# A change to a kernel

A Trainium2 kernel in Tile for eight cores. Each change is traced through the code before it is run; then its result is given, and at the end why.

## The inputs

From the reference program:

~~~python
kernel_name = 'mk_recurrent_d2_jaxref_r8_622134'
~~~

The reference program's inputs, by name, type and shape, before any split over the cores:

~~~text
L0_attn_x: bfloat16 [16, 256, 256]
L0_attn_nu_log: bfloat16 [32]
L0_attn_theta_log: bfloat16 [32]
L0_attn_B_re: bfloat16 [32, 256]
L0_attn_B_im: bfloat16 [32, 256]
L0_attn_C_re: bfloat16 [256, 32]
L0_attn_C_im: bfloat16 [256, 32]
L0_attn_D: bfloat16 [256]
L0_ffn_proj1: bfloat16 [1024, 256]
L0_ffn_proj1_bias: bfloat16 [1024]
L0_ffn_proj2: bfloat16 [256, 1024]
L0_ffn_proj2_bias: bfloat16 [256]
L0_ffn_gate_w: bfloat16 [256, 8]
L1_attn_Wq: bfloat16 [256, 3072]
L1_attn_Wkv_a: bfloat16 [256, 128]
L1_attn_kv_norm_w: bfloat16 [64]
L1_attn_Wkv_b: bfloat16 [64, 4096]
L1_attn_Wo: bfloat16 [2048, 256]
L1_ffn_base_w: bfloat16 [256, 256]
L1_ffn_base_b: bfloat16 [256]
L1_ffn_router_w: bfloat16 [8, 256]
L1_ffn_router_b: bfloat16 [8]
L1_ffn_lora_A: bfloat16 [8, 256, 16]
L1_ffn_lora_B: bfloat16 [8, 16, 256]
~~~

## The kernel

This version passes the check below.

~~~python
import ml_dtypes
import numpy as np
import concourse.bass as bass
import concourse.tile as tile
from concourse import mybir
from concourse.libnrt import PhysicalAddress
from concourse.replica_groups import get_dma_mask_from_physical, logical_to_physical_core_id
F32 = mybir.dt.float32
BF = mybir.dt.bfloat16
ACT = mybir.ActivationFunctionType
ALU = mybir.AluOpType
AX = mybir.AxisListType
MUL, ADD, SUB = ALU.mult, ALU.add, ALU.subtract
PI = float(np.pi)
SCALE = float(1.0 / np.sqrt(192.0))
MAGIC = 12582912.0
C1 = 6.28125
C2 = float(2 * np.pi - 6.28125)
CORES = ("core_a", "core_b", "hbm")
GROUP = [list(range(8))]
def input_shard_spec():
    return {
        "L0_attn_x": (CORES, None, None),
        "L1_attn_Wq": (None, CORES),
        "L1_attn_Wkv_b": (None, CORES),
        "L1_attn_Wo": (CORES, None),
    }
class _InOrder:
    def __init__(self, tc, engine):
        self.tc, self.engine, self.on = tc, engine, False
    def __getattr__(self, name):
        emit = getattr(self.engine, name)
        def call(*args, **kwargs):
            ins = emit(*args, **kwargs)
            if self.on:
                self.tc.keep_in_program_order(ins)
            return ins
        return call
def _consts():
    bf = ml_dtypes.bfloat16
    ident = np.eye(128, dtype=np.float32)
    src = np.array([0] * 32 + [1] * 32 + [0] * 32 + [1] * 32)
    dst = np.array([0] * 32 + [1] * 32 + [1] * 32 + [0] * 32)
    lane = np.arange(128) % 32
    dup = ((src[:, None] == dst[None, :]) & (lane[:, None] == lane[None, :])).astype(np.float32)
    one = np.zeros((128, 128), dtype=np.float32)
    one[0] = 1.0
    freqs = 1.0 / 10000.0 ** (np.arange(0, 64, 2, dtype=np.float32) / np.float32(64.0))
    t = np.arange(256, dtype=np.float32)
    ang = (t[:, None] * freqs[None, :].astype(np.float32)).astype(np.float64)
    cos, sin = np.cos(ang), np.sin(ang)
    cosT = np.concatenate([cos.T] * 4, axis=0)
    sinT = np.concatenate([sin.T, -sin.T] * 2, axis=0)
    first = np.concatenate([ident, dup, one], axis=1).astype(bf)
    trig = np.concatenate([cosT, sinT], axis=1).astype(bf)
    tok = np.stack([np.concatenate([cos, cos], 1), np.concatenate([sin, sin], 1)], axis=1)
    tok = tok.reshape(2, 128, 2, 64).transpose(1, 2, 0, 3).reshape(128, 256).astype(np.float32)
    return first, trig, tok
def kernel(tc, ins, outs):
    nc = tc.nc
    out = outs[0]
    first_np, trig_np, tok_np = _consts()
    first_d = nc.inline_tensor(first_np, name="cfirst")
    trig_d = nc.inline_tensor(trig_np, name="ctrig")
    tok_d = nc.inline_tensor(tok_np, name="ctok")
    V, S, G, T = (_InOrder(tc, e) for e in (nc.vector, nc.scalar, nc.gpsimd, nc.tensor))
    with (
        tc.tile_pool(name="w", bufs=1) as w,
        tc.tile_pool(name="wk", bufs=2) as wk,
        tc.tile_pool(name="ps", bufs=2, space=bass.MemoryType.PSUM) as ps,
    ):
        def sb(shape, dt, name):
            return w.tile(shape, dt, name=name)
        def pa(shape, dt=F32, name="pa"):
            return ps.tile(list(shape), dt, name=name, tag="a", bufs=4)
        def pS(shape, dt=F32, name="pS"):
            return ps.tile(list(shape), dt, name=name, tag="S", bufs=2)
        x = sb([128, 4, 256], BF, "x")
        xv = ins["L0_attn_x"][:].rearrange("b (t p) d -> p (b t) d", p=128)
        cb = sb([128, 384], BF, "cb")
        ident, dup, one = cb[:, 0:128], cb[:, 128:256], cb[:, 256:384]
        vec = sb([10, 128], BF, "vec")
        dummy = sb([128, 1], F32, "dummy")
        V.memset(dummy[:], 0.0)
        heat = sb([128, 512], BF, "heat")
        V.memset(heat[:], 0.0)
        ph = pS((128, 2, 512))
        def warm(n, pin=True):
            for i in range(n):
                ins = T.matmul(ph[:, i % 2, :], heat[:, 0:128], heat[:], start=True, stop=True)
                if pin:
                    tc.keep_in_program_order(ins)
        warm(7, False)
        vec2 = sb([2, 32], BF, "vec2")
        nc.sync.dma_start(x[:, 0:2], xv[:, 0:2])
        nc.scalar.dma_start(cb[:], first_d[:])
        nc.sync.dma_start(vec2[0:1, :], ins["L0_attn_theta_log"][:].unsqueeze(0))
        nc.scalar.dma_start(vec2[1:2, :], ins["L0_attn_nu_log"][:].unsqueeze(0))
        nc.sync.dma_start(x[:, 2:4], xv[:, 2:4])
        S.activation(dummy[:], dummy[:], ACT.Exp)
        p1 = sb([128, 8, 256], BF, "p1")
        nc.sync.dma_start(p1[:], ins["L0_ffn_proj1"][:].rearrange("(t p) e -> p t e", p=128))
        G.dma_start(vec[0:8, :], ins["L0_ffn_proj1_bias"][:].rearrange("(t p) -> t p", p=128))
        G.dma_start(vec[8:10, :], ins["L0_attn_D"][:].rearrange("(t p) -> t p", p=128))
        bb = sb([64, 256], BF, "bb")
        nc.scalar.dma_start(bb[0:32, :], ins["L0_attn_B_re"][:])
        nc.scalar.dma_start(bb[32:64, :], ins["L0_attn_B_im"][:])
        wqs = sb([128, 2, 384], BF, "wqs")
        nc.sync.dma_start(wqs[:], ins["L1_attn_Wq"][:].rearrange("(t p) e -> p t e", p=128))
        kvb = sb([64, 512], BF, "kvb")
        nc.sync.dma_start(kvb[:], ins["L1_attn_Wkv_b"][:])
        wos = sb([128, 2, 256], BF, "wos")
        nc.sync.dma_start(wos[:], ins["L1_attn_Wo"][:].rearrange("(h p) e -> p h e", p=128))
        p2 = sb([128, 2, 1024], BF, "p2")
        nc.sync.dma_start(p2[:], ins["L0_ffn_proj2"][:].rearrange("(t p) h -> p t h", p=128))
        cc = sb([128, 2, 64], BF, "cc")
        nc.sync.dma_start(cc[:, :, 0:32], ins["L0_attn_C_re"][:].rearrange("(t p) n -> p t n", p=128))
        nc.sync.dma_start(cc[:, :, 32:64], ins["L0_attn_C_im"][:].rearrange("(t p) n -> p t n", p=128))
        rows = sb([128, 520], BF, "rows")
        tt = sb([128, 256], F32, "tt")
        G.iota(tt[:], [[1, 256]], base=0, channel_multiplier=0, allow_small_or_imprecise_dtypes=True)
        G.memset(rows[:], 0.0)
        nc.sync.dma_start(rows[0:1, 0:256], ins["L0_ffn_proj2_bias"][:].unsqueeze(0))
        wkva = sb([128, 2, 128], BF, "wkva")
        nc.sync.dma_start(wkva[:], ins["L1_attn_Wkv_a"][:].rearrange("(t p) e -> p t e", p=128))
        tg = sb([128, 2, 256], BF, "tg")
        nc.sync.dma_start(tg[:].rearrange("p c t -> p (c t)"), trig_d[:])
        tok = sb([128, 2, 2, 64], F32, "tok")
        nc.sync.dma_start(tok[:].rearrange("p c t n -> p (c t n)"), tok_d[:])
        kvw = sb([128, 64], BF, "kvw")
        nc.sync.dma_start(kvw[:], ins["L1_attn_kv_norm_w"][:].partition_broadcast(128))
        bw = sb([128, 2, 256], BF, "bw")
        nc.sync.dma_start(bw[:], ins["L1_ffn_base_w"][:].rearrange("(t p) e -> p t e", p=128))
        rw = sb([8, 256], BF, "rw")
        nc.sync.dma_start(rw[:], ins["L1_ffn_router_w"][:])
        nc.sync.dma_start(rows[0:1, 256:512], ins["L1_ffn_base_b"][:].unsqueeze(0))
        nc.sync.dma_start(rows[0:1, 512:520], ins["L1_ffn_router_b"][:].unsqueeze(0))
        la = sb([128, 2, 8, 16], BF, "la")
        for k in range(2):
            nc.sync.dma_start(la[:, k], ins["L1_ffn_lora_A"][:, k * 128:(k + 1) * 128, :].rearrange("e p r -> p e r"))
        lb = sb([128, 256], BF, "lb")
        nc.sync.dma_start(lb[:], ins["L1_ffn_lora_B"][:].rearrange("e r d -> (e r) d"))
        nhalf = sb([128, 2], F32, "nhalf")
        V.memset(nhalf[:], -0.5)
        half = sb([128, 1], F32, "half")
        V.memset(half[:], 0.5)
        off = sb([128, 1], F32, "off")
        V.memset(off[0:64], 0.25)
        V.memset(off[64:128], 0.0)
        sgn = sb([128, 1], F32, "sgn")
        V.memset(sgn[0:96], 1.0)
        V.memset(sgn[96:128], -1.0)
        def transpose_batch(src, dst, nm):
            p = pa([128, 2, 256], BF, nm)
            for k in range(2):
                for i in range(2):
                    T.transpose(p[:, k, i * 128:(i + 1) * 128], src[:, i, k * 128:(k + 1) * 128], ident)
            V.tensor_copy(dst[:], p[:])
        xnT = [sb([128, 2, 256], BF, f"xnT{b}") for b in range(2)]
        p1T = sb([128, 2, 1024], BF, "p1T")
        vT = sb([128, 10], F32, "vT")
        tn = sb([128, 2], F32, "tn")
        vb = sb([128, 8], F32, "vb")
        sm = sb([128, 8], F32, "sm")
        rn = sb([128, 4], F32, "rn")
        trig1 = sb([128, 256], F32, "trig1")
        trig2 = sb([128, 256], F32, "trig2")
        trn = sb([128, 256], F32, "trn")
        rt = sb([128, 256], F32, "rt")
        bT = sb([128, 2, 128], BF, "bT")
        p2T = sb([128, 8, 256], BF, "p2T")
        ccx = sb([128, 2, 128], BF, "ccx")
        cT = sb([128, 256], BF, "cT")
        dD = sb([128, 2, 128], BF, "dD")
        pay = sb([128, 3, 256], BF, "pay")
        wt = sb([128, 8, 768], BF, "wt")
        wka = sb([128, 2, 128], BF, "wka")
        l0n = {}
        xns = [wk.tile([128, 2, 256], BF, name="xn") for b in range(2)]
        for b in range(2):
            l0n[b] = [wk.tile([128, 2, n], F32, name=nm) for nm, n in (("l0st", 6), ("l0mv", 2), ("l0rs", 1))]
        def l0_bn(b, i):
            V.bn_stats(l0n[b][0][:, i, :], x[:, 2 * b + i, :])
        def l0_aggr(b, i):
            V.bn_aggr(l0n[b][1][:, i, :], l0n[b][0][:, i, :])
        def l0_rstd(b):
            st, mv, rs = l0n[b]
            V.tensor_scalar(rs[:, :, 0], mv[:, :, 1], 1e-5, None, ADD)
            G.tensor_tensor(rs[:, :, 0], rs[:, :, 0], nhalf[:], ALU.pow)
        def l0_apply(b, i):
            st, mv, rs = l0n[b]
            V.tensor_scalar(xns[b][:, i, :], x[:, 2 * b + i, :], mv[:, i, 0:1], rs[:, i, 0:1], SUB, MUL)
        def l0_xt(b):
            transpose_batch(xns[b], xnT[b], "xnTp")
        def p1_transpose(k):
            p = pa((128, 1024), BF)
            for h in range(8):
                T.transpose(p[:, h * 128:(h + 1) * 128], p1[:, h, k * 128:(k + 1) * 128], ident)
            if k:
                V.tensor_copy(p1T[:, k, :], p[:])
            else:
                S.copy(p1T[:, k, :], p[:])
        def vec_columns():
            vp = pa((128, 10), BF)
            T.transpose(vp[:], vec[:], ident[0:10, 0:10])
            V.tensor_copy(vT[:], vp[:])
        def gelu_bias():
            V.scalar_tensor_tensor(vb[:], trig2[:, 0:8], 0.0, vT[:, 0:8], MUL, ADD)
        def phase_load():
            vr = sb([2, 4, 32], BF, "vr")
            V.tensor_copy(vr[:], vec2[:].unsqueeze(1).to_broadcast([2, 4, 32]))
            vp = pS((128, 2), BF)
            T.transpose(vp[:], vr[:].rearrange("p a n -> p (a n)"), ident[0:2, 0:2])
            V.tensor_copy(tn[:], vp[:])
            S.activation(sm[:, 3:4], tn[:, 0:1], ACT.Exp)
            S.activation(sm[:, 0:1], tn[:, 1:2], ACT.Exp)
        def phase_step(n):
            if n == 0:
                V.tensor_scalar(rn[:, 0:1], sm[:, 3:4], 1.0 / (2 * PI), None, MUL)
                V.tensor_scalar(sm[:, 1:2], sm[:, 0:1], 1.0, None, ADD)
                S.activation(sm[:, 2:3], sm[:, 1:2], ACT.Exp, scale=-1.0)
                S.activation(dummy[:], sm[:, 2:3], ACT.Sin)
            elif n == 1:
                V.tensor_scalar(rn[:, 1:2], rn[:, 0:1], MAGIC, MAGIC, ADD, SUB)
            elif n == 2:
                V.scalar_tensor_tensor(rn[:, 2:3], rn[:, 1:2], -C1, sm[:, 3:4], MUL, ADD)
            elif n == 3:
                V.scalar_tensor_tensor(rn[:, 3:4], rn[:, 1:2], -C2, rn[:, 2:3], MUL, ADD)
            elif n == 4:
                V.tensor_scalar(sm[:, 4:5], rn[:, 3:4], 1.0 / (2 * PI), None, MUL)
            elif n == 5:
                V.tensor_scalar(trig2[:], tt[:], sm[:, 4:5], off[:], MUL, ADD)
            elif n == 6:
                V.tensor_scalar(trn[:], trig2[:], MAGIC, MAGIC, ADD, SUB)
            else:
                V.tensor_tensor(trig2[:], trig2[:], trn[:], SUB)
                S.activation(trig2[:], trig2[:], ACT.Sin, scale=6.283185)
                S.activation(dummy[:], trig2[:, 0:1], ACT.Gelu)
        def decay_small():
            V.tensor_tensor(sm[:, 5:6], sm[:, 2:3], sm[:, 2:3], MUL)
            V.tensor_scalar(sm[:, 5:6], sm[:, 5:6], -1.0, 1.0, MUL, ADD)
            V.tensor_scalar(sm[:, 5:6], sm[:, 5:6], 0.0, None, ALU.max)
            G.tensor_tensor(sm[:, 5:6], sm[:, 5:6], half[:], ALU.pow)
            G.tensor_scalar(rt[:], tt[:], 0.0, sm[:, 2:3], MUL, ADD)
        def decay_big():
            V.tensor_tensor(sm[:, 6:7], sm[:, 5:6], sgn[:], MUL)
            V.tensor_scalar(trig1[:], trig2[:], sm[:, 6:7], None, MUL)
        def b_transpose():
            p = pa((128, 2, 64), BF)
            for k in range(2):
                T.transpose(p[:, k, :], bb[:, k * 128:(k + 1) * 128], ident[0:64, 0:64])
            V.tensor_copy(bT[:, :, 0:64], p[:])
            V.tensor_copy(bT[:, :, 64:96], p[:, :, 32:64])
            V.tensor_copy(bT[:, :, 96:128], p[:, :, 0:32])
        def p2_transpose(e):
            p = pa((128, 8, 128), BF)
            for h in range(8):
                T.transpose(p[:, h, :], p2[:, e, h * 128:(h + 1) * 128], ident)
            V.tensor_copy(p2T[:, :, e * 128:(e + 1) * 128], p[:])
        def c_transpose():
            G.tensor_copy(ccx[:, :, 0:32], cc[:, :, 0:32])
            G.tensor_scalar(ccx[:, :, 32:64], cc[:, :, 32:64], -1.0, None, MUL)
            G.tensor_scalar(ccx[:, :, 64:96], cc[:, :, 0:32], -1.0, None, MUL)
            G.tensor_scalar(ccx[:, :, 96:128], cc[:, :, 32:64], -1.0, None, MUL)
            p = pa((128, 256), BF)
            for k in range(2):
                T.transpose(p[:, k * 128:(k + 1) * 128], ccx[:, k, :], ident)
            V.tensor_scalar(cT[:], p[:], 0.5, None, MUL)
            for k in range(2):
                G.tensor_scalar(dD[:, k, :], ident, vT[:, 8 + k:9 + k], 0.5, MUL, MUL)
        fold = sb([128, 768], BF, "fold")
        def fold_weights():
            for k in range(2):
                G.tensor_copy(pay[:, 1, k * 128:(k + 1) * 128].rearrange("p (h j i) -> p h j i", h=2, j=2),
                              wqs[:, k, :].rearrange("p (h x) -> p h x", h=2)[:, :, 128:192].rearrange("p h (i j) -> p h j i", j=2))
            p = pa((128, 768), BF)
            for hh in range(2):
                for k in range(2):
                    T.transpose(p[:, hh * 256 + k * 128:hh * 256 + (k + 1) * 128], wqs[:, k, hh * 192:hh * 192 + 128], ident)
            for j in range(4):
                T.transpose(p[:, 512 + j * 64:576 + j * 64], kvb[:, j * 128:(j + 1) * 128], ident[0:64, 0:64])
            V.tensor_copy(fold[:], p[:])
        def fold_send():
            p = pa((128, 2, 256))
            for k in range(2):
                for hh in range(2):
                    T.matmul(p[:, 0, k * 128 + hh * 64:k * 128 + hh * 64 + 64], fold[:, hh * 256 + k * 128:hh * 256 + (k + 1) * 128],
                             fold[:, 512 + 2 * hh * 64:576 + 2 * hh * 64], start=True, stop=True)
            for hh in range(2):
                T.matmul(p[hh * 64:hh * 64 + 64, 1, :], fold[:, 576 + 2 * hh * 64:640 + 2 * hh * 64], wos[:, hh, :], start=True, stop=True)
            l0n["pay"] = p
        def pay_send():
            V.tensor_copy(pay[:, 0:3:2, :], l0n["pay"][:])
            with tc.collective(replica_groups=GROUP, shared_outs=[wt[:]], sems=1) as cx0:
                inc = cx0.remote_dma_broadcast_einops(wt[:], pay[:].rearrange("p a c -> p (a c)"), remote_sem=cx0.sems[0], repeat="R p f -> S p R f")
                cx0.wait_inc(cx0.sems[0], inc, acquire=[wt[:]])
        def l1_wka():
            G.tensor_scalar(kvw8[:], kvw[:], 8.0, None, MUL)
            G.tensor_copy(wka[:, :, 0:64], wkva[:, :, 0:64])
            G.tensor_copy(wka[:, :, 64:128].rearrange("p k (j i) -> p k j i", j=2), wkva[:, :, 64:128].rearrange("p k (i j) -> p k j i", j=2))
        def half_silu(fs):
            ts = [wk.tile([128, 256], F32, name="glt", bufs=4) for f in fs]
            us = [wk.tile([128, 256], F32, name="glu", bufs=6) for f in fs]
            for t, f in zip(ts, fs):
                S.activation(t[:], f, ACT.Tanh, scale=0.5)
            for t, u, f in zip(ts, us, fs):
                V.scalar_tensor_tensor(u[:], t[:], 1.0, f, ADD, MUL)
            return us
        x1 = sb([128, 4, 256], F32, "x1")
        every = [[sb([128, 8, 512], BF, "every0")], [sb([128, 8, 256], BF, f"every1{n}") for n in range(2)]]
        hTs, vvs, xmT, xlT, pps, xms = {}, {}, {}, {}, {}, {}
        def l0_hidden(b, h2):
            if h2 == 0:
                hTs[b] = wk.tile([128, 8, 256], BF, name="hT")
            hT = hTs[b]
            p = pa((128, 2, 256))
            for j in range(2):
                h = 2 * h2 + j
                for k in range(2):
                    T.matmul(p[:, j, :], p1T[:, k, h * 128:(h + 1) * 128], xnT[b][:, k, :], start=k == 0, stop=k == 1)
            for j in range(2):
                h = 2 * h2 + j
                S.activation(hT[:, h, :], p[:, j, :], ACT.Gelu, bias=vb[:, h:h + 1])
        def l0_scan(b):
            pu = pS((128, 2, 512))
            for k in range(2):
                T.matmul(pu[:, 0, 0:256], bT[:, k, :], xnT[b][:, k, :], start=k == 0, stop=k == 1)
            uu = wk.tile([128, 256], BF, name="uu")
            V.tensor_tensor(uu[:], pu[:, 0, 0:256], trig1[:], MUL)
            pps[b] = (pu, uu)
        def l0_scan2(b):
            pu, uu = pps[b]
            T.matmul(pu[:, 1, 0:256], dup, uu[:], start=True, stop=True)
            gg = wk.tile([128, 256], F32, name="gg")
            V.tensor_tensor_scan(gg[:], rt[:], pu[:, 1, 0:256], 0.0, MUL, ADD)
            vv = wk.tile([128, 256], BF, name="vv")
            l0n["gg", b] = gg
            vvs[b] = vv
        def l0_scan3(b):
            V.tensor_tensor(vvs[b][:], l0n["gg", b][:], trig2[:], MUL)
        def l0_out(b, j):
            pps[b, j] = pa((128, 512))
            pp, hT, vv = pps[b, j], hTs[b], vvs[b]
            ts = slice(j * 128, (j + 1) * 128)
            f = pp[:, 0:256]
            y = pp[:, 256:512]
            T.matmul(f, one, rows[:, 0:256], start=True, stop=False)
            for h in range(8):
                T.matmul(f, hT[:, h, ts], p2T[:, h, :], start=False, stop=h == 7)
            T.matmul(y, vv[:, ts], cT[:], start=True, stop=False)
            for k in range(2):
                T.matmul(y[:, k * 128:(k + 1) * 128], xnT[b][:, k, ts], dD[:, k, :], start=False, stop=k == 1)
        def l0_tail(b):
            xms[b] = [wk.tile([128, 2, 256], BF, name="xm"), wk.tile([128, 2, 256], F32, name="xf"), wk.tile([128, 2, 256], BF, name="xl"),
                      wk.tile([128, 2, 6], F32, name="l1st"), wk.tile([128, 2, 2], F32, name="l1mv"), wk.tile([128, 2, 2], F32, name="l1rs"),
                      [wk.tile([128, 256], F32, name="glu", bufs=6) for j in range(2)]]
        def tail_step(b, *steps):
            xm, xf, xl, st, mv, rs, us = xms[b]
            for n, j in steps:
                i = 2 * b + j
                u, f, y = us[j], pps[b, j][:, 0:256], pps[b, j][:, 256:512]
                if n == 9:
                    l0n["t", j] = wk.tile([128, 256], F32, name="glt", bufs=4)
                    S.activation(l0n["t", j][:], f, ACT.Tanh, scale=0.5)
                elif n == 0:
                    t = l0n["t", j]
                    V.scalar_tensor_tensor(u[:], t[:], 1.0, f, ADD, MUL)
                elif n == 1:
                    V.tensor_tensor(u[:], u[:], y, MUL)
                elif n == 2:
                    V.tensor_tensor(x1[:, i, :], u[:], x[:, i, :], ADD)
                elif n == 3:
                    V.bn_stats(st[:, j, :], x1[:, i, :])
                elif n == 4:
                    V.bn_aggr(mv[:, j, :], st[:, j, :])
                elif n == 5:
                    V.tensor_scalar(rs[:, j, 0:1], mv[:, j, 1:2], 1e-5, None, ADD)
                    G.tensor_tensor(rs[:, j, 0:1], rs[:, j, 0:1], nhalf[:, 0:1], ALU.pow)
                elif n == 6:
                    V.tensor_scalar(xm[:, j, :], x1[:, i, :], mv[:, j, 0:1], rs[:, j, 0:1], SUB, MUL)
                elif n == 7:
                    V.tensor_scalar(rs[:, :, 0], mv[:, :, 1], 1e-5, None, ADD)
                    G.tensor_tensor(rs[:, :, 0], rs[:, :, 0], nhalf[:], ALU.pow)
                else:
                    V.scalar_tensor_tensor(rs[:, j, 1:2], mv[:, j, 0:1], -1.0, rs[:, j, 0:1], MUL, MUL)
        def l0_xl(b):
            xm, xf, xl, st, mv, rs, us = xms[b]
            for j in range(2):
                i = 2 * b + j
                if b:
                    V.tensor_scalar(xf[:, j, :], x1[:, i, :], rs[:, j, 0:1], rs[:, j, 1:2], MUL, ADD)
                else:
                    S.activation(xf[:, j, :], x1[:, i, :], ACT.Identity, bias=rs[:, j, 1:2], scale=rs[:, j, 0:1])
                G.tensor_tensor(xl[:, j, :], xf[:, j, :], xm[:, j, :], SUB)
            xlT[b] = xl
        def l0_xmt(b):
            xmT[b] = sb([128, 2, 256], BF, f"xmT{b}")
            transpose_batch(xms[b][0], xmT[b], "xmTp")
        def l1_weights():
            p = pa((128, 2, 264), BF)
            for k in range(2):
                for o in range(2):
                    T.transpose(p[:, k, o * 128:(o + 1) * 128], bw[:, o, k * 128:(k + 1) * 128], ident)
                T.transpose(p[:, k, 256:264], rw[:, k * 128:(k + 1) * 128], ident[0:8, 0:8])
            V.tensor_copy(bwT[:], p[:])
        bwT = sb([128, 2, 264], BF, "bwT")
        res = sb([128, 4, 256], BF, "res")
        c1 = sb([128, 4, 65], BF, "c1")
        V.memset(c1[:, :, 64:65], 1.0)
        ctxT = [sb([128, 8, 256], BF, f"ctxT{b}") for b in range(2)]
        rcs = sb([128, 2, 2, 16], F32, "rcs")
        kvw8 = sb([128, 64], BF, "kvw8")
        onec = sb([128, 1], BF, "onec")
        V.memset(onec[:], 1.0)
        mid = sb([128, 512], BF, "mid")
        kTs, kcs = {}, {}
        def l1_kv(b):
            xT = xmT[b]
            pk = pS((128, 2, 128)) if b == 0 else pa((128, 2, 128))
            for i in range(2):
                for k in range(2):
                    T.matmul(pk[:, i, :], xT[:, k, i * 128:(i + 1) * 128], wka[:, k, :], start=k == 0, stop=k == 1)
            sq = wk.tile([128, 64], F32, name="sq")
            ss = wk.tile([128, 2], F32, name="ss")
            for i in range(2):
                S.activation(sq[:], pk[:, i, 0:64], ACT.Square, accum_out=ss[:, i:i + 1])
            G.tensor_scalar(ss[:], ss[:], 64.0 * 1.1920928955078125e-07, None, ADD)
            G.tensor_tensor(ss[:], ss[:], nhalf[:], ALU.pow)
            kcs[b] = (pk, ss, wk.tile([128, 2, 160], BF, name="kr"))
        def l1_kr(b):
            pk, ss, kr = kcs[b]
            m1 = wk.tile([128, 2, 64], F32, name="m1")
            m2 = wk.tile([128, 2, 64], F32, name="m2")
            V.tensor_tensor(m1[:], pk[:, :, 64:128], tok[:, 0], MUL)
            V.tensor_tensor(m2[:], pk[:, :, 64:128], tok[:, 1], MUL)
            lo, hi = slice(0, 32), slice(32, 64)
            def rep(a, n):
                return a.unsqueeze(2).to_broadcast([128, 2, n, 32])
            G.tensor_tensor(kr[:].rearrange("p i (n c) -> p i n c", c=32)[:, :, 0:5:2], rep(m1[:, :, lo], 3), rep(m2[:, :, hi], 3), SUB)
            G.tensor_tensor(kr[:].rearrange("p i (n c) -> p i n c", c=32)[:, :, 1:4:2], rep(m1[:, :, hi], 2), rep(m2[:, :, lo], 2), ADD)
        def l1_c(b):
            pk, ss, kr = kcs[b]
            for i in range(2):
                V.scalar_tensor_tensor(c1[:, 2 * b + i, 0:64], pk[:, i, 0:64], ss[:, i:i + 1], kvw8[:], MUL, MUL)
        def l1_kt(b):
            kr = kcs[b][2]
            pkT = pa((128, 2, 256), BF)
            kT = wk.tile([128, 3, 256], BF, name="kT")
            for s in range(2):
                for i in range(2):
                    T.transpose(pkT[:, s, i * 128:(i + 1) * 128], kr[:, i, s * 32:s * 32 + 128], ident)
            (V.tensor_copy if b else S.copy)(kT[:, 1:3], pkT[:])
            pcT = pa((128, 256), BF)
            for i in range(2):
                c = c1[:, 2 * b + i, 0:64]
                for e in range(2):
                    T.transpose(pcT[e * 64:e * 64 + 64, i * 128:(i + 1) * 128], c, ident)
            S.copy(kT[:, 0], pcT[:])
            kTs[b] = kT
        qs, Ps, cxs = {}, {}, {}
        def l1_q(b, hf, g2, t2=None, late=False):
            xT = xmT[b]
            if g2 == 0:
                qs[b, hf] = wk.tile([128, 3, 4, 256], BF, name="q", bufs=3)
            q = qs[b, hf]
            pr = pa((128, 2, 256))
            for j in range(2):
                r = hf * 4 + g2 * 2 + j
                for k in range(2):
                    T.matmul(pr[:, j, :], wt[:, r, 256 + k * 128:384 + k * 128], xT[:, k, :], start=k == 0, stop=k == 1)
            pq = pa((128, 2, 256))
            for j in range(2):
                r = hf * 4 + g2 * 2 + j
                for k in range(2):
                    T.matmul(pq[:, j, :], wt[:, r, k * 128:128 + k * 128], xT[:, k, :], start=k == 0, stop=k == 1)
            gs = slice(g2 * 2, g2 * 2 + 2)
            rS = wk.tile([128, 2, 256], BF, name="rS", bufs=4)
            S.copy(rS[:], pr[:])
            if late or g2:
                S.copy(q[:, 0, gs, :], pq[:])
            else:
                V.tensor_copy(q[:, 0, gs, :], pq[:])
            def rope():
                (t2 or G).tensor_tensor(q[:, 2, gs, :], rS[:], tg[:, 1].unsqueeze(1).to_broadcast([128, 2, 256]), MUL)
                V.tensor_tensor(q[:, 1, gs, :], rS[:], tg[:, 0].unsqueeze(1).to_broadcast([128, 2, 256]), MUL)
            if late:
                return rope
            rope()
        def pexp(pt):
            P = wk.tile([128, 2, 512], BF, name="P", tag="P", bufs=8)
            S.activation(P[:], pt[:], ACT.Exp, scale=SCALE)
            return P
        def l1_s(b, hf, g2, late=False):
            q, kT = qs[b, hf], kTs[b]
            st = pS((128, 2, 512))
            na = 2 if g2 < 2 else 4
            for s in range(3):
                for e in range(2):
                    es = slice(e * 64, e * 64 + 64)
                    if g2 < 2:
                        T.matmul(st[:, e, :], kT[es, s, 0:128], q[es, s, 2 * g2:2 * g2 + 2, :].rearrange("p a t -> p (a t)"), start=s == 0, stop=s == 2)
                    else:
                        T.matmul(st[:, e, :].rearrange("p (a t) -> p a t", a=4), kT[es, s, 128:256], q[es, s, :, 128:256], start=s == 0, stop=s == 2)
            def rest():
                P = pexp(st)
                d = P[:].rearrange("p e (a t) -> p e a t", a=na)[:, :, :, 0:128]
                G.affine_select(d, d, [[0, 2], [0, na], [1, 128]], ALU.is_ge, 0.0, base=0, channel_multiplier=-1)
                Ps[b, hf, g2] = P
            if late:
                return rest
            rest()
        def l1_ctx(b, hf, qt):
            if (hf, qt) == (0, 0):
                cxs[b] = wk.tile([128, 2, 16, 64], BF, name="cx")
            cx = cxs[b]
            for g2 in range(2):
                P = Ps[b, hf, g2][:].rearrange("p e (a t) -> p e a t", a=2)
                P1v = Ps[b, hf, 2][:].rearrange("p e (a t) -> p e a t", a=4)
                po = pa((128, 4, 65))
                for j in range(2):
                    for e in range(2):
                        o = po[:, 2 * j + e, :]
                        T.matmul(o, P[:, e, j, qt * 128:(qt + 1) * 128], c1[:, 2 * b, :], start=True, stop=qt == 0)
                        if qt:
                            T.matmul(o, P1v[:, e, 2 * g2 + j, :], c1[:, 2 * b + 1, :], start=False, stop=True)
                h0 = hf * 8 + g2 * 4
                rc = rcs[:, b, qt, h0:h0 + 4].unsqueeze(2)
                V.reciprocal(rc, po[:, :, 64:65])
                V.tensor_tensor(cx[:, qt, h0:h0 + 4, :], po[:, :, 0:64], rc.to_broadcast([128, 4, 64]), MUL)
        def l1_ct(b, hf, qt):
            cx = cxs[b]
            pt = pa((128, 4, 128), BF)
            for j in range(4):
                T.transpose(pt[:, j, :], cx[:, qt, hf * 8 + 2 * j:hf * 8 + 2 * j + 2, :].rearrange("p h c -> p (h c)"), ident)
            (S.copy if b and (hf, qt) != (1, 1) else V.tensor_copy)(ctxT[b][:, hf * 4:hf * 4 + 4, qt * 128:(qt + 1) * 128], pt[:])
        gts, uus = {}, {}
        def l1_gates(b):
            xlt = wk.tile([128, 2, 256], BF, name="xlt")
            transpose_batch(xlT[b], xlt, "xlTp")
            gts[b] = xlt
        def l1_gates2(b):
            xT, xlt = xmT[b], gts[b]
            plog = pa((128, 2, 8))
            for i in range(2):
                ts = slice(i * 128, (i + 1) * 128)
                T.matmul(plog[:, i, :], one, rows[:, 512:520], start=True, stop=False)
                for k in range(2):
                    T.matmul(plog[:, i, :], xT[:, k, ts], bwT[:, k, 256:264], start=False, stop=False)
                    T.matmul(plog[:, i, :], xlt[:, k, ts], bwT[:, k, 256:264], start=False, stop=k == 1)
            lg = wk.tile([128, 2, 8], F32, name="lg")
            V.tensor_copy(lg[:], plog[:])
            t8 = wk.tile([128, 2, 8], F32, name="t8")
            sel = wk.tile([128, 2, 8], F32, name="sel")
            ex = wk.tile([128, 2, 8], F32, name="ex")
            for i in range(2):
                V.max(t8[:, i, :], lg[:, i, :])
            V.tensor_tensor(ex[:], lg[:], t8[:, :, 0:1].to_broadcast([128, 2, 8]), SUB)
            S.activation(ex[:], ex[:], ACT.Exp)
            V.memset(t8[:, :, 2:8], -3.0e38)
            for i in range(2):
                V.match_replace(sel[:, i, :], t8[:, i, :], lg[:, i, :], 3.0e38)
            V.tensor_scalar(sel[:], sel[:], 3.0e38, None, ALU.is_equal)
            V.tensor_tensor(ex[:], ex[:], sel[:], MUL)
            gs = wk.tile([128, 2], F32, name="gs")
            V.tensor_reduce(gs[:], ex[:], AX.X, ADD)
            V.reciprocal(gs[:], gs[:])
            gate = wk.tile([128, 2, 8, 16], BF, name="gate")
            for i in range(2):
                V.tensor_scalar(gate[:, i], ex[:, i, :].unsqueeze(2).to_broadcast([128, 8, 16]), gs[:, i:i + 1], 2.0, MUL, MUL)
            gts[b] = gate
        def l1_gates3(b):
            xT, gate = xmT[b], gts[b]
            pgx = pa((128, 2, 256))
            for i in range(2):
                T.matmul(pgx[:, 0, i * 128:(i + 1) * 128], gate[:, i].rearrange("p e r -> p (e r)"), ident, start=True, stop=True)
            for k in range(2):
                T.matmul(pgx[:, 1, :], la[:, k].rearrange("p e r -> p (e r)"), xT[:, k, :], start=k == 0, stop=k == 1)
            gx = wk.tile([128, 256], F32, name="gx")
            S.copy(gx[:], pgx[:, 0, :])
            V.tensor_tensor(mid[:, b * 256:(b + 1) * 256], pgx[:, 1, :], gx[:], MUL)
        def l1_gate_path(b):
            pf = pa((128, 2, 256))
            for j in range(2):
                f = pf[:, j, :]
                ts = slice((2 * b + j) * 128, (2 * b + j + 1) * 128)
                T.matmul(f, one, rows[:, 256:512], start=True, stop=False)
                for k in range(2):
                    T.matmul(f, xmT[b][:, k, j * 128:(j + 1) * 128], bwT[:, k, 0:256], start=False, stop=False)
                T.matmul(f, mid[:, ts], lb[:], start=False, stop=True)
            uus[b] = half_silu([pf[:, j, :] for j in range(2)])
        def l1_z(b, j, lo, hi):
            for h in range(lo, hi):
                T.matmul(pzs[b, j][:], ctxT[b][:, h, j * 128:(j + 1) * 128], wt[:, h, 512:768], start=h == 0, stop=h == 7)
        def l1_res(b, j):
            i = 2 * b + j
            v = wk.tile([128, 256], F32, name="glv", bufs=2)
            V.scalar_tensor_tensor(v[:], uus[b][j][:], 0.5, pzs[b, j][:], MUL, MUL)
            V.tensor_tensor(res[:, i, :], v[:], x1[:, i, :], ADD)
        def l1_finish(b, j, alloc=pa):
            pzs[b, j] = alloc((128, 256))
            l1_z(b, j, 0, 8)
            l1_res(b, j)
        pzs = {}
        ov = out[:].rearrange("(r b) (t p) d -> b r t p d", b=2, p=128)
        def routes(arm):
            chip = arm.logical - arm.logical % 8
            phys = [logical_to_physical_core_id(chip + r, arm.node_id_4, trn_type="TRN2") for r in range(8)]
            masks = [get_dma_mask_from_physical(p, phys[0]) for p in phys]
            return PhysicalAddress.from_phys(phys[0], node_id=arm.node_id_4), masks
        def send(cx, parts):
            for arm in tc.SwitchCoreId([mybir.EngineType.Pool], n=512):
                root, masks = routes(arm)
                r = arm.logical % 8
                for sem, dst, b, lo, hi in parts:
                    cx.remote_dma(dst[:, r], res[:, 2 * b + lo:2 * b + hi].rearrange("p t d -> p (t d)"), remote_sem=cx.sems[sem],
                                  pid=root.pnc, routing_id=root.rid, dma_engine_mask=masks[r])
                if r == 0:
                    for sem, dst, b, lo, hi in parts:
                        cx.wait_inc(cx.sems[sem], sum(m.bit_count() for m in masks), acquire=[dst[:]])
        def store(src, b, lo, hi):
            for t in range(lo, hi):
                for rh in range(2):
                    nc.sync.dma_start(ov[b, rh * 4:rh * 4 + 4, t].rearrange("r p d -> p r d"),
                                      src[:, rh * 4:rh * 4 + 4, (t - lo) * 256:(t - lo + 1) * 256])
        def unsafe_sums(src):
            mn = wk.tile([128, 2], F32, name="mn")
            ok = wk.tile([128, 2], BF, name="ok")
            V.tensor_reduce(mn[:, 0:1], src, AX.X, ALU.min)
            V.tensor_reduce(mn[:, 1:2], src, AX.X, ALU.max)
            V.tensor_scalar(mn[:, 0:1], mn[:, 0:1], 1e-30, None, ALU.is_gt)
            V.scalar_tensor_tensor(ok[:, 0:1], mn[:, 1:2], 1e20, mn[:, 0:1], ALU.is_lt, MUL)
            return ok
        def unsafe_flag(ok):
            pf = pa((1, 1))
            T.matmul(pf[:], ok[:, 0:1], onec[:], start=True, stop=True)
            flag = wk.tile([1, 1], mybir.dt.int32, name="flag")
            V.tensor_scalar(flag[:], pf[:], 128.0, None, ALU.is_lt)
            return flag
        def load_flag(flag):
            loads, vals = nc.values_load_multi_w_load_instructions(
                flag[:], min_val=0, max_val=1, skip_runtime_bounds_check_because="a comparison wrote 0 or 1")
            for ld in loads:
                tc.keep_in_program_order(ld)
            return vals[0]
        def safe_attention(b):
            kT, xT = kTs[b], xmT[b]
            with tc.For_i(0, 8, 1) as r:
                rr = bass.ds(r, 1)
                p = pS((128, 2, 256))
                for k in range(2):
                    T.matmul(p[:, 0, :], wt[:, rr, 256 + k * 128:384 + k * 128].rearrange("p a c -> p (a c)"), xT[:, k, :], start=k == 0, stop=k == 1)
                for k in range(2):
                    T.matmul(p[:, 1, :], wt[:, rr, k * 128:128 + k * 128].rearrange("p a c -> p (a c)"), xT[:, k, :], start=k == 0, stop=k == 1)
                rS = wk.tile([128, 256], BF, name="rSs", bufs=1)
                q = wk.tile([128, 3, 256], BF, name="qsafe", bufs=1)
                V.tensor_copy(rS[:], p[:, 0, :])
                V.tensor_copy(q[:, 0, :], p[:, 1, :])
                for s in range(2):
                    V.tensor_tensor(q[:, 1 + s, :], rS[:], tg[:, s], MUL)
                cx = wk.tile([128, 2, 2, 64], BF, name="cxs", bufs=1)
                for qt in range(2):
                    nk = 128 * (qt + 1)
                    for e in range(2):
                        es = slice(e * 64, e * 64 + 64)
                        p = pS((128, 256))
                        for s in range(3):
                            T.matmul(p[:, 0:nk], q[es, s, qt * 128:(qt + 1) * 128], kT[es, s, 0:nk], start=s == 0, stop=s == 2)
                        sc = wk.tile([128, 256], F32, name="sc", bufs=1)
                        V.tensor_copy(sc[:, 0:nk], p[:, 0:nk])
                        dg = sc[:, nk - 128:nk]
                        G.affine_select(dg, dg, [[-1, 128]], ALU.is_ge, -3.0e38, base=0, channel_multiplier=1)
                        mx = wk.tile([128, 1], F32, name="mx", bufs=1)
                        V.tensor_reduce(mx[:], sc[:, 0:nk], AX.X, ALU.max)
                        V.tensor_scalar(sc[:, 0:nk], sc[:, 0:nk], mx[:], None, SUB)
                        P = wk.tile([128, 256], BF, name="Ps", bufs=1)
                        S.activation(P[:, 0:nk], sc[:, 0:nk], ACT.Exp, scale=SCALE)
                        pt = pS((128, 256), BF)
                        for kb in range(qt + 1):
                            T.transpose(pt[:, kb * 128:(kb + 1) * 128], P[:, kb * 128:(kb + 1) * 128], ident)
                        PT = wk.tile([128, 256], BF, name="PT", bufs=1)
                        V.tensor_copy(PT[:, 0:nk], pt[:, 0:nk])
                        po = pS((128, 65))
                        for kb in range(qt + 1):
                            T.matmul(po[:], PT[:, kb * 128:(kb + 1) * 128], c1[:, 2 * b + kb, :], start=kb == 0, stop=kb == qt)
                        V.reciprocal(mx[:], po[:, 64:65])
                        V.tensor_scalar(cx[:, qt, e, :], po[:, 0:64], mx[:], None, MUL)
                    pt = pS((128, 128), BF)
                    T.transpose(pt[:], cx[:, qt].rearrange("p e c -> p (e c)"), ident)
                    V.tensor_copy(ctxT[b][:, rr, qt * 128:(qt + 1) * 128], pt[:].unsqueeze(1))
            for j in range(2):
                l1_finish(b, j, pS)
        def guarded(bad, b):
            with tc.If(load_flag(bad)):
                state = T.on, G.on, S.on, V.on
                T.on = G.on = S.on = V.on = False
                safe_attention(b)
                T.on, G.on, S.on, V.on = state
        V.on = G.on = True
        l0_bn(0, 0)
        l0_bn(0, 1)
        l0_aggr(0, 0)
        l0_aggr(0, 1)
        l0_rstd(0)
        phase_load()
        warm(3)
        l0_bn(1, 0)
        phase_step(0)
        l0_bn(1, 1)
        phase_step(1)
        l0_apply(0, 0)
        phase_step(2)
        l0_apply(0, 1)
        phase_step(3)
        l0_aggr(1, 0)
        phase_step(4)
        l0_aggr(1, 1)
        phase_step(5)
        l0_rstd(1)
        phase_step(6)
        l0_xt(0)
        phase_step(7)
        p1_transpose(0)
        p1_transpose(1)
        vec_columns()
        gelu_bias()
        l0_apply(1, 0)
        l0_apply(1, 1)
        l0_hidden(0, 0)
        b_transpose()
        decay_small()
        l0_hidden(0, 1)
        fold_weights()
        l0_xt(1)
        decay_big()
        l0_scan(0)
        l0_hidden(0, 2)
        p2_transpose(0)
        l0_scan2(0)
        l0_hidden(0, 3)
        p2_transpose(1)
        l0_scan3(0)
        T.on = True
        l0_hidden(1, 0)
        c_transpose()
        fold_send()
        pay_send()
        for e in every[0] + every[1]:
            G.memset(e[:], 0.0)
        l0_scan(1)
        l0_out(0, 0)
        l0_scan2(1)
        l0_hidden(1, 1)
        l0_tail(0)
        tail_step(0, (9, 0), (0, 0), (1, 0))
        l0_scan3(1)
        l0_out(0, 1)
        tail_step(0, (2, 0))
        l0_hidden(1, 2)
        l0_hidden(1, 3)
        tail_step(0, (9, 1), (0, 1), (3, 0), (1, 1), (4, 0), (2, 1), (5, 0), (3, 1), (4, 1), (5, 1), (6, 0), (6, 1), (8, 0), (8, 1))
        l1_wka()
        l0_out(1, 0)
        l0_out(1, 1)
        l0_tail(1)
        S.on = True
        tail_step(1, (9, 0))
        S.activation(dummy[:], l0n["t", 0][:, 0:1], ACT.Exp)
        tail_step(1, (9, 1), (0, 0))
        l0_xmt(0)
        l0_xl(0)
        tail_step(1, (1, 0), (0, 1), (2, 0))
        l1_kv(0)
        tail_step(1, (1, 1))
        l1_kr(0)
        rope = [l1_q(0, 0, 0, t2=V, late=True)]
        tail_step(1, (3, 0), (2, 1))
        l1_c(0)
        tail_step(1, (4, 0), (3, 1))
        rope.append(l1_q(0, 0, 1, late=True))
        rope[0]()
        tail_step(1, (4, 1), (7, 0))
        rope[1]()
        rope.append(l1_q(0, 1, 0, late=True))
        tail_step(1, (6, 0), (6, 1), (8, 0), (8, 1))
        l1_kt(0)
        rope.append(l1_q(0, 1, 1, t2=V, late=True))
        rope[2]()
        l1_s(0, 0, 0)
        l0_xmt(1)
        rope[3]()
        rest = l1_s(0, 0, 1, late=True)
        l1_kv(1)
        l1_kr(1)
        rest()
        l1_c(1)
        l1_s(0, 0, 2)
        l1_q(1, 0, 0, t2=V)
        l1_s(0, 1, 0)
        V.on = False
        l1_weights()
        l1_q(1, 0, 1)
        l1_s(0, 1, 1)
        l1_ctx(0, 0, 0)
        l1_s(0, 1, 2)
        l1_ctx(0, 0, 1)
        l1_kt(1)
        l1_q(1, 1, 0)
        l1_gates(0)
        l1_s(1, 0, 0)
        l1_gates2(0)
        l1_ct(0, 0, 0)
        l0_xl(1)
        l1_ct(0, 0, 1)
        l1_q(1, 1, 1)
        l1_s(1, 0, 1)
        l1_ctx(0, 1, 0)
        l1_ctx(0, 1, 1)
        l1_gates3(0)
        l1_gates(1)
        l1_s(1, 0, 2)
        with tc.collective(replica_groups=GROUP, shared_outs=[e[:] for b in range(2) for e in every[b]], sems=3) as cx1:
            l1_ct(0, 1, 0)
            l1_ct(0, 1, 1)
            l1_gate_path(0)
            ok = unsafe_sums(rcs[:, 0].rearrange("p q h -> p (q h)"))
            l1_gates2(1)
            l1_s(1, 1, 2)
            bad = unsafe_flag(ok)
            l1_finish(0, 0)
            l1_ctx(1, 0, 0)
            l1_s(1, 1, 0)
            l1_s(1, 1, 1)
            l1_finish(0, 1)
            guarded(bad, 0)
            send(cx1, [(0, every[0][0], 0, 0, 2)])
            store(every[0][0], 0, 0, 2)
            l1_ctx(1, 0, 1)
            l1_gates3(1)
            l1_ctx(1, 1, 0)
            l1_ct(1, 0, 0)
            l1_ctx(1, 1, 1)
            l1_ct(1, 0, 1)
            l1_gate_path(1)
            for j in range(2):
                pzs[1, j] = pS((128, 256))
                l1_z(1, j, 0, 4)
            V.on = True
            l1_ct(1, 1, 0)
            l1_ct(1, 1, 1)
            ok = unsafe_sums(rcs[:, 1].rearrange("p q h -> p (q h)"))
            l1_z(1, 0, 4, 8)
            l1_res(1, 0)
            bad = unsafe_flag(ok)
            l1_z(1, 1, 4, 8)
            l1_res(1, 1)
            guarded(bad, 1)
            send(cx1, [(1 + n, every[1][n], 1, n, n + 1) for n in range(2)])
            for n in range(2):
                store(every[1][n], 1, n, n + 1)
~~~

## The check

Each version is built for the chip and then run in the instruction-level simulator with its race detector on. The run must end, and the outputs must be finite and agree with the reference within bounds. A version can fail by a data race, a semaphore race, a deadlock, NaN or inf, wrong values, a read of memory that it has not written, or a refusal by the build. The simulator fills memory that was never written with NaN and refuses most reads of bytes that still belong to an earlier tile. Tile gives a tile its slot at its first write; tiles of one tag take their slots in the order in which the code first writes them, while other ready work may be reordered; a deadlock over slots is found when the kernel is built.

## Change 1, to the kernel above

~~~diff
--- before.py
+++ after.py
@@ -608,7 +608,7 @@
             masks = [get_dma_mask_from_physical(p, phys[0]) for p in phys]
             return PhysicalAddress.from_phys(phys[0], node_id=arm.node_id_4), masks
         def send(cx, parts):
-            for arm in tc.SwitchCoreId([mybir.EngineType.Pool], n=512):
+            for arm in tc.SwitchCoreId([mybir.EngineType.Pool, mybir.EngineType.SP], n=512):
                 root, masks = routes(arm)
                 r = arm.logical % 8
                 for sem, dst, b, lo, hi in parts:
@@ -617,6 +617,8 @@
                 if r == 0:
                     for sem, dst, b, lo, hi in parts:
                         cx.wait_inc(cx.sems[sem], sum(m.bit_count() for m in masks), acquire=[dst[:]])
+                    for sem, dst, b, lo, hi in parts:
+                        store(dst, b, lo, hi)
         def store(src, b, lo, hi):
             for t in range(lo, hi):
                 for rh in range(2):
@@ -744,8 +746,6 @@
         c_transpose()
         fold_send()
         pay_send()
-        for e in every[0] + every[1]:
-            G.memset(e[:], 0.0)
         l0_scan(1)
         l0_out(0, 0)
         l0_scan2(1)
@@ -833,7 +833,6 @@
             l1_finish(0, 1)
             guarded(bad, 0)
             send(cx1, [(0, every[0][0], 0, 0, 2)])
-            store(every[0][0], 0, 0, 2)
             l1_ctx(1, 0, 1)
             l1_gates3(1)
             l1_ctx(1, 1, 0)
@@ -855,5 +854,3 @@
             l1_res(1, 1)
             guarded(bad, 1)
             send(cx1, [(1 + n, every[1][n], 1, n, n + 1) for n in range(2)])
-            for n in range(2):
-                store(every[1][n], 1, n, n + 1)
~~~

### Trace

1. The hunks in order.
 - `send`: the switch's engine list grows from Pool to Pool and SP.
 - `send`, `r == 0` arm: a second loop calls `store(dst, b, lo, hi)` after the `wait_inc` loop. It reads the `every` tiles and writes `out` from the SP queue.
 - After `pay_send()`: the `G.memset(e[:], 0.0)` over three tiles goes (`every0` [128,8,512], `every10` and `every11` [128,8,256]).
 - Two groups of unconditional `store` calls go. No PSUM bank, pool tag or semaphore count changes.

2. Names and indices. `store` is defined after `send` but in the same function, and is first called at `send(cx1, ...)`, well after its `def`. Call one has part (0, every[0][0], 0, 0, 2): t = 0 reads columns 0:256 and t = 1 reads 256:512, each for rh = 0 and 1, so four DMAs. Call two has parts (1, every[1][0], 1, 0, 1) and (2, every[1][1], 1, 1, 2). There `(t - lo)` is 0 both times, columns 0:256, two DMAs each. These are exactly the removed calls: `ov[0, 0:4, 0]` through `ov[1, 4:8, 1]`, eight stores, every block once.

3. Who writes `every` before the root reads it? For r = 0..7 each core sends `res[:, 2*b+lo:2*b+hi]` to `dst[:, r]` of core `phys[0]`. For part 0 that is 512 elements per partition, the full row; for parts 1 and 2 it is 256. Eight rows fill the tile on the root. No byte depended on the zero fill there.

4. Can a store start before the data lands? The root waits with `cx.wait_inc(cx.sems[sem], sum(m.bit_count() for m in masks), acquire=[dst[:]])`, a count over all eight masks. Send two uses sems 1 and 2, one per tile, so increments of one part cannot satisfy the other's wait. The stores follow in the same arm and read the acquired tile, so the dependency from the wait to SP is generated by Tile. The Trainium skill's DMA page warns that only the full count means the data has landed; the sum over all masks is that full count, unchanged.

5. Is SP allowed inside the arm? `nc.sync.dma_start` is an SP instruction and the list now names `mybir.EngineType.SP`. HBM is the target and SBUF the source, bf16 as before. `dst` has 128 partitions, so the DMA shape is as before. On SP, besides `guarded`, the neighbours ahead of the switch are the input loads, none of which waits on a later step.

6. Do the other seven cores read bytes nobody wrote? Their arms have r = 1..7, so they skip both the wait and the store. With the unconditional stores gone, no line on those cores reads `every`. The removed zero fill and its only reader there leave together.

7. What about slots and remote addresses? Without the memset, the first write of `every` comes from the collective and the remote DMAs. `wt` already takes this path: it is never written before `shared_outs=[wt[:]]` in `pay_send`. The `every` tiles come from pool `w` under distinct names, one buffer each, so no earlier tile owns the slot and the space total is unchanged. The same program on each core gives the same addresses.

8. Could a remote write collide with something on the root? The memset was the only local write to `every`, and it is gone. The remaining local reader is the store, behind the wait. Each tile is used once, so no second send overwrites it while a store reads.

9. Could the switch deadlock? The root's Pool waited in its arm already. Its SP now waits on that wait's result, and the sends of the other cores need Pool and `res`, not SP's stores. No other core waits for the root's store before sending: send two reads the second half's results only. `guarded` may occupy engines, but it precedes each send as before.

10. What of `out` on cores 1..7? It was zeros there (only core `phys[0]` gets remote rows), and is now never written. Zeros cannot agree with a reference, so a passing check cannot have compared those copies. Whether it tests them for finiteness is not among the printed lines; that is left open.

11. Weighing. No certain fault was found. The riskiest new access is SP's conditional read of `every`, closed by `cx.wait_inc(..., acquire=[dst[:]])` in the same arm with SP in the engine list. What remains is how the builder treats SP DMAs in a 512-way switch, and unwritten `out` on non-root cores, which would show as NaN. The forecast is a pass.

Verdict before the run: it passes the check (chance of passing: 69 in 100).

### Result

The version passed the check.

## Why change 1 passed

A near version read memory that it had not written, or went out of bounds:

~~~text
concourse.bass_interp.WorkerFailure: Worker process crashed during simulation: 2 (exit code 1), 5 (exit code 1)
Worker 2 raised RuntimeError: Attempt to read data for sbuf tensor every0_207 (id: 63) accessed memory that's uninitialized
(The other workers' errors are in this exception's `raised`, and on stderr.)
~~~

From that version to this one:

~~~diff
--- before.py
+++ after.py
@@ -609,5 +609,5 @@
             return PhysicalAddress.from_phys(phys[0], node_id=arm.node_id_4), masks
         def send(cx, parts):
-            for arm in tc.SwitchCoreId([mybir.EngineType.Pool], n=512):
+            for arm in tc.SwitchCoreId([mybir.EngineType.Pool, mybir.EngineType.SP], n=512):
                 root, masks = routes(arm)
                 r = arm.logical % 8
@@ -618,4 +618,6 @@
                     for sem, dst, b, lo, hi in parts:
                         cx.wait_inc(cx.sems[sem], sum(m.bit_count() for m in masks), acquire=[dst[:]])
+                    for sem, dst, b, lo, hi in parts:
+                        store(dst, b, lo, hi)
         def store(src, b, lo, hi):
             for t in range(lo, hi):
@@ -832,5 +834,4 @@
             guarded(bad, 0)
             send(cx1, [(0, every[0][0], 0, 0, 2)])
-            store(every[0][0], 0, 0, 2)
             l1_ctx(1, 0, 1)
             l1_gates3(1)
@@ -854,4 +855,2 @@
             guarded(bad, 1)
             send(cx1, [(1 + n, every[1][n], 1, n, n + 1) for n in range(2)])
-            for n in range(2):
-                store(every[1][n], 1, n, n + 1)
~~~

The change is safest or weakest at the reader of `every` on the seven cores where nothing fills it. Each `cx.remote_dma(dst[:, r], ...)` goes to the core that `root` names, so only that core's tiles receive rows. `G.memset(e[:], 0.0)` used to give the other cores bytes to read; it is gone.

The near version also lacks that memset and still calls `store(every[0][0], 0, 0, 2)` on every core. Workers 2 and 5 crashed; worker 2's message, the only one printed, names `every0_207` as uninitialized. The deciding rule, that a store's `dma_start` may not read SBUF memory never written, is the simulator's, in that message.

Here the calls stand under `if r == 0:` as `store(dst, b, lo, hi)`, with SP added to the switch, so the other arms never read `every`. On the root, eight senders fill `dst[:, 0]` to `dst[:, 7]`, whole rows each. `cx.wait_inc(..., acquire=[dst[:]])` executes nothing itself; it makes the root's later reads, the SP stores, wait for the count over all eight masks. The Trainium skill's DMA page agrees that only the full count shows that the data landed. The simulator pass does not settle a chip run (not run).

The trace in hindsight. Step 6 decided it: no line on the other cores reads `every`, so the fill and its reader leave together; step 4 covers the root.

Step 9 is false: "The root's Pool waited in its arm already." Here `wait_inc`, called without `block_collective=True`, itself holds no engine; the stores wait, on SP, both before and after the change.

Step 5 is false for the second switch: "the neighbours ahead of the switch are the input loads". The root's SP then also has the first send's four stores ahead of it. Neither slip changes the result.

Step 10 left open how the check treats `out` on the other cores, and step 11 how the builder treats SP in the switch. The pass shows both are accepted here, without showing which copies are compared.

To carry over. When a zero fill is removed from a buffer that only one core receives into, list every read of it on the other cores and check that the same arm guards each one; on the receiver, check that the count acquired covers all senders.
